# A change to a kernel

A Trainium2 kernel in raw Bass. Each change is traced through the code before it is run; then its result is given, and at the end why.

## The inputs

From the reference program:

~~~python
kernel_name = 'mk_dlrm_tower_d1_rec_r8_4579c4'
~~~

The reference program's inputs, by name, type and shape:

~~~text
dense_ctx: float32 [512, 16]
ids: int32 [512, 32]
tbl_0: float32 [12500, 256]
tbl_1: float32 [1250, 256]
tbl_2: float32 [1000, 256]
tbl_3: float32 [12500, 256]
tbl_4: float32 [1250, 256]
tbl_5: float32 [1000, 256]
tbl_6: float32 [12500, 256]
tbl_7: float32 [1250, 256]
tbl_8: float32 [1250, 256]
tbl_9: float32 [1000, 256]
tbl_10: float32 [1250, 256]
tbl_11: float32 [1250, 256]
tbl_12: float32 [1250, 256]
tbl_13: float32 [1000, 256]
tbl_14: float32 [1000, 256]
tbl_15: float32 [1250, 256]
tbl_16: float32 [1250, 256]
tbl_17: float32 [12500, 256]
tbl_18: float32 [12500, 256]
tbl_19: float32 [12500, 256]
tbl_20: float32 [1000, 256]
tbl_21: float32 [1000, 256]
tbl_22: float32 [1000, 256]
tbl_23: float32 [1250, 256]
tbl_24: float32 [1000, 256]
tbl_25: float32 [1250, 256]
tbl_26: float32 [1000, 256]
tbl_27: float32 [1250, 256]
tbl_28: float32 [1250, 256]
tbl_29: float32 [1000, 256]
tbl_30: float32 [1250, 256]
tbl_31: float32 [1000, 256]
W_top1: float32 [512, 512]
b_top1: float32 [512]
W_top2: float32 [512, 256]
b_top2: float32 [256]
W_top3: float32 [256, 1]
~~~

## The kernel

This version passes the check below. Lines that stand in the diff are not repeated here, as marked.

~~~python
import concourse.bass as bass
from concourse import mybir
from contextlib import ExitStack
FIELDS = 32
DIM = 256
BATCH = 512
CONTEXT = 16
HIDDEN1 = 512
HIDDEN2 = 256
P = 128
LANES = P // FIELDS
HALVES = DIM // P
BLOCK = P
GROUPS = BLOCK // LANES
BLOCKS = BATCH // BLOCK
PAIR = 2
PAIRS = GROUPS // PAIR
QUAD = 4
QUADS = GROUPS // QUAD
PER_QUAD = QUAD // PAIR
OCTET = 8
OCTETS = GROUPS // OCTET
PER_OCTET = OCTET // PAIR
COLS = FIELDS // (P // FIELDS)
# ... lines 25 to 35 stand in the diff
    int32 = mybir.dt.int32
    ALU = mybir.AluOpType
    ACT = mybir.ActivationFunctionType
    ctx = ExitStack()
    with ctx:
        def sb(name, shape, dt=fp32):
            return ctx.enter_context(nc.sbuf_tensor(name, shape, dt))
        def ps(name, shape):
            return ctx.enter_context(nc.psum_tensor(name, shape, fp32))
        def sem(name):
            return ctx.enter_context(nc.semaphore(name))
        ids_sb = sb("ids_sb", [P, 1 + BLOCKS * GROUPS], int32)
        rows_now = [sb(f"rows_now{half}", [P, REFILL], int32) for half in range(2)]
# ... lines 49 to 57 stand in the diff
        w3_sb = sb("w3_sb", [P, N2])
# ... lines 59 to 64 stand in the diff
        h2 = sb("h2", [P, N2, BLOCK])
        y = sb("y", [1, BATCH])
# ... lines 67 to 78 stand in the diff
        ident_set = sem("ident_set")
        gathered = [sem(f"gathered{s}") for s in range(GROUPS)]
        w1_in = sem("w1_in")
        w1c_in = sem("w1c_in")
        w2_in = sem("w2_in")
        w3_in = sem("w3_in")
# ... lines 85 to 100 stand in the diff
        y_done = sem("y_done")
# ... lines 102 to 108 stand in the diff
        stored = sem("stored")
        block = ctx.enter_context(nc.Block())
        @block.sync
        def _(sp):
            sp.dma_start(ids_sb[:, :], ids).then_inc(ids_in, 16)
            sp.dma_start(b1_sb[:, :], b1).then_inc(b1_in, 16)
            sp.dma_start(b2_sb[:, :], b2).then_inc(b2_in, 16)
            sp.dma_start(w3_sb[:, :], w3).then_inc(w3_in, 16)
            sp.dma_start(context_sb[:, :], context_t).then_inc(context_in, 16)
            sp.dma_start(w1c_sb[:, :], w1c).then_inc(w1c_in, 16)
            for i in range(W1_LOADS):
                sp.wait_ge(gathered[PAIR * (i + 1)], 16)
                planes = slice(i * COLS // W1_LOADS, (i + 1) * COLS // W1_LOADS)
                sp.dma_start(w1_sb[:, planes, :], w1[:, planes, :]).then_inc(w1_in, 16)
            sp.wait_ge(gathered[PAIR * (W1_LOADS + 1)], 16)
            sp.dma_start(w2_sb[:, :, :], w2.rearrange("(k p) m -> p k m", p=P)).then_inc(w2_in, 16)
            sp.wait_ge(y_copied, BLOCKS)
            sp.dma_start(out, y[:, :]).then_inc(stored, 16)
            sp.wait_ge(stored, 16)
        @block.gpsimd
        def _(pool):
            def gather(s):
                pool.indirect_dma_start(
                    emb[:, s, :], None, tables,
                    bass.IndirectOffsetOnAxis(ap=rows_now[s // REFILL][:, s % REFILL:s % REFILL + 1], axis=0),
                ).then_inc(gathered[s], 16)
            pool.memset(ident[:, :], 0.0).then_inc(ident_zero, 1)
            pool.wait_ge(ident_zero, 1)
            pool.affine_select(out=ident[:, :], in_=ident[:, :], compare_op=ALU.not_equal, fill=1.0,
                               base=0, pattern=[[-1, P]], channel_multiplier=1).then_inc(ident_set, 1)
            for s in range(GROUPS):
                if s % REFILL == 0:
                    pool.wait_ge(refilled[s // REFILL], 1)
                gather(s)
            with pool.Fori(1, BLOCKS) as t:
                for s in range(GROUPS):
                    if s % REFILL == 0:
                        pool.wait_ge(refilled[s // REFILL], t + 1)
                    if s % PAIR == 0:
                        pool.wait_ge(transposed, PAIRS * t + (s // PAIR + 1 - PAIRS))
# ... lines 149 to 167 stand in the diff
                for g in range(PAIR):
                    pe.wait_ge(gathered[PAIR * k + g], 16 * t + 16)
                    if g == 0 and not (first and k < 2):
                        pe.wait_ge(rest_set, PAIRS * t + (k - 1))
                    for h in range(HALVES):
                        done = nc.tensor.transpose(turned_ps[k % 2][:, g, h, :],
                                                   emb[:, PAIR * k + g, h * P:(h + 1) * P], ident[:, :])
                done.then_inc(transposed, 1)
            def dots(k, t, first_block=False):
                q, first = divmod(PAIR * k, QUAD)
                pe.wait_ge(rest_set, PAIRS * t + (k + 1))
                if first == 0 and not (first_block and q < 2):
                    pe.wait_ge(z_set, QUADS * t + (q - 1))
                for g in range(PAIR):
                    for h in range(HALVES):
                        parts_of_x = split[:, k % SPLIT_BUFS, g, h, :, :]
# ... lines 184 to 235 stand in the diff
                        done = nc.tensor.matmul(parts_ps[i][c * PART:(c + 1) * PART, :],
                                                z[:, j, q * PART:(q + 1) * PART],
                                                w1_sb[:, j, i * NARROW:(i + 1) * NARROW],
                                                start=(jj == 0), stop=(jj == COLS // PARTS - 1))
# ... lines 240 to 316 stand in the diff
            def columns(at):
                return slice(at, at + REFILL) if isinstance(at, int) else bass.ds(at, REFILL)
# ... lines 319 to 346 stand in the diff
                relu(h2[:, 0, :], h2_ps[0], b2_sb[:, 0:1]).then_inc(h2_dve, 1)
# ... lines 348 to 384 stand in the diff
            dve.wait_ge(ident_set, 1)
            nc.vector.tensor_reduce(fold[:, :], ident[:, :].rearrange("p (c s) -> p s c", c=PARTS),
                                    mybir.AxisListType.X, ALU.add).then_inc(fold_set, 1)
            dve.wait_ge(b1_in, 16)
            dve.wait_ge(b2_in, 16)
# ... lines 390 to 423 stand in the diff
                if not (first and q < 2):
                    act.wait_ge(z_set, QUADS * t + (q - 1))
                for lane in range(LANES):
                    of_lane = slice(lane * FIELDS, (lane + 1) * FIELDS)
# ... lines 428 to 465 stand in the diff
    i, j = np.triu_indices(FIELDS, k=1)
    at[(j // COLS) * FIELDS + i, j % COLS] = np.arange(len(i))
    at[(i // COLS) * FIELDS + j, i % COLS] = np.arange(len(i))
    return at
def kernel(**inputs):
    import numpy as np
    import concourse.bacc as bacc
    from concourse.bass_utils import run_bass_kernel_spmd
    tables = [np.asarray(inputs[f"tbl_{f}"]) for f in range(FIELDS)]
    first_row = np.concatenate([[0], np.cumsum([t.shape[0] for t in tables])[:-1]]).astype(np.int32)
    ids = np.asarray(inputs["ids"]).reshape(BLOCKS, OCTETS, LANES, OCTET, FIELDS)
    w1 = np.asarray(inputs["W_top1"])
    at = _pair_rows()
    w1_planes = np.zeros((P, COLS, HIDDEN1), w1.dtype)
    w1_planes[at >= 0] = w1[at[at >= 0]]
    arrays = {
        "ids": np.concatenate([np.tile(first_row, LANES).reshape(P, 1),
                               ids.transpose(2, 4, 0, 1, 3).reshape(P, BLOCKS * GROUPS)], axis=1),
        "tables": np.concatenate(tables, axis=0),
        "context_t": np.ascontiguousarray(np.asarray(inputs["dense_ctx"]).T),
        "w1": w1_planes,
        "w1c": np.ascontiguousarray(w1[-CONTEXT:]),
        "b1": np.ascontiguousarray(np.asarray(inputs["b_top1"]).reshape(N1, P).T),
        "w2": np.asarray(inputs["W_top2"]),
        "b2": np.ascontiguousarray(np.asarray(inputs["b_top2"]).reshape(N2, P).T),
        "w3": np.ascontiguousarray(np.asarray(inputs["W_top3"]).reshape(N2, P).T),
    }
    nc = bacc.Bacc("TRN2", target_bir_lowering=False, num_devices=1)
    args = [nc.dram_tensor(name, a.shape, mybir.dt.from_np(a.dtype), kind="ExternalInput").ap()
            for name, a in arrays.items()]
    out = nc.dram_tensor("y_out", (1, BATCH), mybir.dt.float32, kind="ExternalOutput").ap()
    dlrm_tower(nc, *args, out)
    r = run_bass_kernel_spmd(nc, [arrays], core_ids=[0])
    return r.results[0]["y_out"].reshape(BATCH, 1)
~~~

## The check

Each version is built for the chip and then run in the instruction-level simulator with its race detector on. The run must end, and the outputs must be finite and agree with the reference within bounds. A version can fail by a data race, a semaphore race, a deadlock, NaN or inf, wrong values, a read of memory that it has not written, or a refusal by the build. The simulator fills memory that was never written with NaN and refuses most reads of bytes that still belong to an earlier tile. The race detector takes semaphore waits and drains, with what follows from them, as order. Queue order serves between TensorE's matmuls and transposes, except in the row-tile case below; on another engine it does not order a compute instruction's write after an earlier compute instruction's read, whatever the distance. It also counts as data races, when nothing orders them, two engines on one PSUM bank and 32-partition quadrant, reads included; two matmuls from different row tiles of one tiling mode into one bank and quadrant; and two Pool instructions in which different Q7 cores both read or both write the same 16 partitions, the cores being counted from each operand's start partition. A wait on an engine's compute instruction covers its earlier compute instructions. Most reads of SBUF or PSUM bytes last written under another tensor's name are refused, padding included.

## Change 1, to the kernel above

~~~diff
--- before.py
+++ after.py
@@ -25,11 +25,11 @@
 N1 = HIDDEN1 // P
 N2 = HIDDEN2 // P
 SPLIT_BUFS = 4
-LAG = 2
 REFILL = GROUPS // 2
 PART = LANES * OCTET
 PARTS = P // PART
 NARROW = HIDDEN1 // 2
+FIRST_PARTS = PER_OCTET + 2
 W1_LOADS = 4
 def dlrm_tower(nc, ids, tables, context_t, w1, w1c, b1, w2, b2, w3, out):
     fp32 = mybir.dt.float32
@@ -49,9 +49,9 @@
         ident = sb("ident", [P, P])
         emb = sb("emb", [P, GROUPS, DIM])
         split = sb("split", [P, SPLIT_BUFS, PAIR, HALVES, 2, P], mybir.dt.float32r)
+        whole = sb("whole", [P, QUAD, HALVES, P])
         halved = sb("halved", [P, 2, QUAD, FIELDS])
         z = sb("z", [P, COLS, BLOCK])
-        z_before = sb("z_before", [P, COLS, BLOCK])
         w1_sb = sb("w1_sb", [P, COLS, HIDDEN1])
         w1c_sb = sb("w1c_sb", [CONTEXT, HIDDEN1])
         w2_sb = sb("w2_sb", [P, N1, HIDDEN2])
@@ -59,6 +59,7 @@
         b1_sb = sb("b1_sb", [P, N1])
         b2_sb = sb("b2_sb", [P, N2])
         context_sb = sb("context_sb", [CONTEXT, BATCH])
+        context_now = sb("context_now", [CONTEXT, BLOCK])
         fold = sb("fold", [P, PART])
         parts = [sb(f"parts{i}", [P, 2, NARROW]) for i in range(2)]
         h1 = sb("h1", [P, N1, BLOCK])
@@ -67,12 +68,11 @@
         turned_ps = [ps("turned_ps0", [P, PAIR, HALVES, P]), ps("turned_ps1", [P, PAIR, HALVES, P])]
         dots_ps = [ps(f"dots_ps{i}", [P, QUAD, 2, P]) for i in range(2)]
         tail_ps = [ps(f"tail_ps{i}", [P, 512]) for i in range(2)]
-        h1_ps = [tail_ps[n % 2][:, 0:BLOCK] for n in range(N1)]
+        parts_ps = [tail_ps[i][:, 0:NARROW] for i in range(2)]
+        folded_ps = [tail_ps[n // 2][:, NARROW + (n % 2) * PART:NARROW + (n % 2 + 1) * PART] for n in range(N1)]
+        late_folded_ps = [dots_ps[0][:, n, 0, 0:PART] for n in range(N1)]
         h2_ps = [tail_ps[m][:, 0:BLOCK] for m in range(N2)]
-        y_ps = tail_ps[0][0:1, BLOCK:2 * BLOCK]
-        parts_ps = [tail_ps[i][:, 0:NARROW] for i in range(2)]
-        folded_ps = [[dots_ps[q % 2][:, (n // 2) * (QUAD // 2) + n % 2, 0, 0:PART] for n in range(N1)]
-                     for q in range(OCTETS)]
+        y_ps = tail_ps[1][0:1, BLOCK:2 * BLOCK]
         ids_in = sem("ids_in")
         refilled = [sem("refilled0"), sem("refilled1")]
         ident_zero = sem("ident_zero")
@@ -85,16 +85,15 @@
         b1_in = sem("b1_in")
         b2_in = sem("b2_in")
         context_in = sem("context_in")
+        context_set = sem("context_set")
         transposed = sem("transposed")
         rounded = sem("rounded")
         rest_set = sem("rest_set")
         dotted = sem("dotted")
         halved_set = sem("halved_set")
         z_set = sem("z_set")
-        z_moved = sem("z_moved")
-        h1_done = sem("h1_done")
-        h1_dve = sem("h1_dve")
-        h1_act = sem("h1_act")
+        z_act = sem("z_act")
+        whole_set = sem("whole_set")
         h2_done = sem("h2_done")
         h2_dve = sem("h2_dve")
         h2_act = sem("h2_act")
@@ -102,7 +101,7 @@
         fold_set = sem("fold_set")
         parts_done = sem("parts_done")
         parts_set = [sem(f"parts_set{i}") for i in range(2)]
-        folded = sem("folded")
+        folded = [sem(f"folded{i}") for i in range(2)]
         folded_dve = sem("folded_dve")
         folded_act = sem("folded_act")
         y_copied = sem("y_copied")
@@ -149,19 +148,28 @@
                     if s % PAIR == 0:
                         pool.nop(nofuse=True)
                     gather(s)
-        def relu_step(k, last):
-            n, rest = (k - 4, 0) if last else divmod(k - 6, 2)
-            return n if 0 <= n < N1 and rest == 0 else None
-        def quad_step(k):
-            q, rest = divmod(k - LAG + 1, PER_QUAD)
-            return q - 1 if rest == 0 and q >= 1 else None
+        LAYER2 = FIRST_PARTS - 1
+        OUTPUT = LAYER2 + PER_OCTET
+        def octet_due(k, offset):
+            q, rest = divmod(k - FIRST_PARTS - offset, PER_OCTET)
+            return (None, None) if rest else (q % OCTETS, 1 if q < 0 else 0)
+        def due(k, offset, first, last):
+            q, back = octet_due(k, offset)
+            if q is None or k == PAIRS or (first and back) or (last and not back and q >= 2):
+                return []
+            return [(q, back)]
         def samples(t):
             return slice(t * BLOCK, (t + 1) * BLOCK) if isinstance(t, int) else bass.ds(t * BLOCK, BLOCK)
-        def octet_step(k, copy_parts, relu_folded):
-            if k in (12, 14):
-                copy_parts((k - 12) // 2)
-            if k in (13, 15):
-                relu_folded((k - 13) // 2)
+        def spread_whole(halve, lanes):
+            octet, place = divmod((QUADS - 1) * QUAD, OCTET)
+            for lane in lanes:
+                at_z = octet * PART + lane * OCTET + place
+                for c in range(P // FIELDS):
+                    at = lane * FIELDS + c * COLS
+                    dst = z[c * FIELDS:(c + 1) * FIELDS, :, at_z:at_z + QUAD]
+                    done = halve(dst.rearrange("p j g -> p g j"),
+                                 dots_ps[(QUADS - 1) % 2][lane * FIELDS:(lane + 1) * FIELDS, :, 0, at:at + COLS])
+            return done
         @block.tensor
         def _(pe):
             def transposes(k, t, first=False):
@@ -184,52 +192,26 @@
                         done = nc.tensor.matmul(dots_ps[q % 2][:, first + g, :, :], parts_of_x[:, 0, :],
                                                 parts_of_x, start=(h == 0), stop=(h == HALVES - 1))
                 done.then_inc(dotted, 1)
-            def first_layer(n, terms, before):
-                if n == 0 and 0 in terms:
-                    pe.wait_ge(z_moved, before + 1)
-                    pe.wait_ge(w1c_in, 16)
-                    pe.wait_ge(w1_in, 16 * W1_LOADS)
-                    pe.wait_ge(context_in, 16)
-                if n >= 2 and 0 in terms:
-                    pe.wait_ge((h1_dve, h1_act)[n % 2], N1 // 2 * before + n // 2)
-                for term in terms:
-                    if term < COLS:
-                        nc.tensor.matmul(h1_ps[n], w1_sb[:, term, n * P:(n + 1) * P], z_before[:, term, :],
-                                         start=(term == 0), stop=False)
-                    else:
-                        nc.tensor.matmul(h1_ps[n], w1c_sb[:, n * P:(n + 1) * P], context_sb[:, samples(before)],
-                                         start=False, stop=True).then_inc(h1_done, 1)
-            def second_layer(m):
-                pe.wait_ge(w2_in, 16)
-                for n in range(N1):
-                    done = nc.tensor.matmul(h2_ps[m], w2_sb[:, n, m * P:(m + 1) * P], h1[:, n, :],
-                                            start=(n == 0), stop=(n == N1 - 1))
-                done.then_inc(h2_done, 1)
-            def output(of):
-                pe.wait_ge(w3_in, 16)
-                for m in range(N2):
-                    pe.wait_ge((h2_dve, h2_act)[m], of + 1)
-                    done = nc.tensor.matmul(y_ps, w3_sb[:, m:m + 1], h2[:, m, :],
-                                            start=(m == 0), stop=(m == N2 - 1))
-                done.then_inc(y_done, 1)
-            def layers_step(k, t):
-                if 4 <= k < 4 + 2 * N1:
-                    n, half = divmod(k - 4, 2)
-                    first_layer(n, range(half * COLS // 2, COLS // 2 + half * (COLS // 2 + 1)), t - 1)
-                if k == 13:
-                    pe.wait_ge(h1_dve, N1 // 2 * t)
-                    pe.wait_ge(h1_act, N1 // 2 * t)
-                if k in (13, 14):
-                    second_layer(k - 13)
-                if k == 15:
-                    output(t - 1)
-            def octet_parts(q, i, t):
-                pe.wait_ge(z_set, QUADS * t + (QUADS // OCTETS) * (q + 1))
-                if q:
-                    pe.wait_ge(parts_set[i], q)
-                elif i == 0:
+            def whole_dots(groups):
+                for g in groups:
+                    for h in range(HALVES):
+                        x = whole[:, g, h, :]
+                        done = nc.tensor.matmul(dots_ps[(QUADS - 1) % 2][:, g, 0, :], x, x,
+                                                start=(h == 0), stop=(h == HALVES - 1))
+                return done
+            def octet_parts(q, i, t, first=False, elsewhere=False):
+                if i == 0:
+                    pe.wait_ge(z_set, QUADS * t + (QUADS // OCTETS) * (q + 1))
+                if q == 0 and i == 0:
+                    pe.wait_ge(context_set, t + 1)
+                if not (first and q == 0):
+                    pe.wait_ge(parts_set[i], OCTETS * t + q)
+                    if not elsewhere:
+                        pe.wait_ge((folded_dve, folded_act)[i], OCTETS * t + q)
+                if q == 0 and not first:
+                    pe.wait_ge((h2_dve, h2_act)[i], t)
+                if q == 1 and i == 1 and not first:
                     pe.wait_ge(y_copied, t)
-                at = t * BLOCK + q * PART
                 for jj in range(COLS // PARTS):
                     for c in range(PARTS):
                         j = c * (COLS // PARTS) + jj
@@ -240,77 +222,94 @@
                     for c in range(PARTS if jj == 0 else 0):
                         units = NARROW // PARTS
                         nc.tensor.matmul(parts_ps[i][c * PART:(c + 1) * PART, c * units:(c + 1) * units],
-                                         context_sb[:, at:at + PART],
+                                         context_now[:, q * PART:(q + 1) * PART],
                                          w1c_sb[:, i * NARROW + c * units:i * NARROW + (c + 1) * units],
                                          start=False, stop=False, skip_group_check=True)
                 done.then_inc(parts_done, 1)
-            def octet_fold(q, t):
-                pe.wait_ge(fold_set, 1)
-                pe.wait_ge(z_set, QUADS * t + (q + 5))
-                if q >= 2:
-                    pe.wait_ge(folded_dve, q - 1)
-                    pe.wait_ge(folded_act, q - 1)
-                for n in range(N1):
-                    i, first = divmod(n * P, NARROW)
-                    if first == 0:
-                        pe.wait_ge(parts_set[i], q + 1)
-                    done = nc.tensor.matmul(folded_ps[q][n], parts[i][:, q % 2, first:first + P], fold[:, :],
+            def octet_fold(q, i, t, to=folded_ps):
+                pe.wait_ge(parts_set[i], OCTETS * t + (q + 1))
+                for n in range(i * N1 // 2, (i + 1) * N1 // 2):
+                    done = nc.tensor.matmul(to[n], parts[i][:, q % 2, n % 2 * P:(n % 2 + 1) * P], fold[:, :],
                                             start=True, stop=True)
-                    if first + P == NARROW:
-                        done.then_inc(folded, 1)
-            def last_step(k, t):
-                if 3 <= k < 3 + N1:
-                    first_layer(k - 3, range(COLS + 1), t - 1)
-                if k == 8:
-                    pe.wait_ge(h1_dve, N1 // 2 * t)
-                    pe.wait_ge(h1_act, N1 // 2 * t)
-                if k in (8, 9):
-                    second_layer(k - 8)
-                if k == 10:
-                    output(t - 1)
-                if k in (11, 13):
-                    octet_parts((k - 11) // 2, 0, t)
-                    octet_parts((k - 11) // 2, 1, t)
-                if k in (12, 14):
-                    octet_fold((k - 12) // 2, t)
-            def last_dots(k, t):
-                if k in (12, 14):
-                    pe.wait_ge(folded_dve, (k - 10) // 2)
-                    pe.wait_ge(folded_act, (k - 10) // 2)
-                dots(k, t)
+                done.then_inc(folded[i], 1)
+            def second_layer(of):
+                pe.wait_ge(folded_dve, OCTETS * of + OCTETS)
+                for m in range(N2):
+                    for n in range(N1):
+                        if m == 0 and n == N1 // 2:
+                            pe.wait_ge(folded_act, OCTETS * of + OCTETS)
+                        done = nc.tensor.matmul(h2_ps[m], w2_sb[:, n, m * P:(m + 1) * P], h1[:, n, :],
+                                                start=(n == 0), stop=(n == N1 - 1))
+                    done.then_inc(h2_done, 1)
+            def output(of):
+                for m in range(N2):
+                    pe.wait_ge((h2_dve, h2_act)[m], of + 1)
+                    done = nc.tensor.matmul(y_ps, w3_sb[:, m:m + 1], h2[:, m, :],
+                                            start=(m == 0), stop=(m == N2 - 1))
+                done.then_inc(y_done, 1)
+            def block_of(t, steps=PAIRS, first=False, last=False):
+                for k in range(steps):
+                    transposes(k, t, first)
+                    if k:
+                        dots(k - 1, t, first)
+                    elif not first:
+                        dots(PAIRS - 1, t - 1)
+                    if first and k == FIRST_PARTS:
+                        pe.wait_ge(fold_set, 1)
+                        pe.wait_ge(w1_in, 16 * W1_LOADS)
+                        pe.wait_ge(w1c_in, 16)
+                    for q, back in due(k, 0, first, last):
+                        octet_parts(q, 0, t - back, first)
+                    for q, back in due(k, 1, first, last):
+                        octet_parts(q, 1, t - back, first)
+                        octet_fold(q, 0, t - back)
+                    for q, back in due(k, 2, first, last):
+                        octet_fold(q, 1, t - back)
+                    if k == LAYER2 and not first:
+                        second_layer(t - 1)
+                    if k == OUTPUT and not first:
+                        pe.wait_ge(folded_act, OCTETS * t + 1)
+                        output(t - 1)
+            def whole_transposes(g, bank):
+                for h in range(HALVES):
+                    done = nc.tensor.transpose(turned_ps[bank][:, g % PAIR, h, :],
+                                               emb[:, GROUPS - QUAD + g, h * P:(h + 1) * P], ident[:, :])
+                done.then_inc(transposed, 1)
             pe.wait_ge(ident_set, 1)
-            for k in range(PAIRS):
-                transposes(k, 0, first=True)
-                if k >= LAG:
-                    dots(k - LAG, 0, first_block=True)
+            block_of(0, first=True)
+            pe.wait_ge(w2_in, 16)
+            pe.wait_ge(w3_in, 16)
             with pe.Fori(1, BLOCKS - 1) as t:
-                for k in range(PAIRS):
-                    transposes(k, t)
-                    if k < LAG:
-                        dots(k - LAG + PAIRS, t - 1)
-                    else:
-                        dots(k - LAG, t)
-                    layers_step(k, t)
+                block_of(t)
             t = BLOCKS - 1
-            for k in range(PAIRS):
-                transposes(k, t)
-                if k < LAG:
-                    dots(k - LAG + PAIRS, t - 1)
-                else:
-                    last_dots(k - LAG, t)
-                last_step(k, t)
-            last_dots(PAIRS - 2, t)
+            block_of(t, PAIRS - 3, last=True)
+            transposes(PAIRS - 3, t)
+            dots(PAIRS - 4, t)
             octet_parts(2, 0, t)
-            last_dots(PAIRS - 1, t)
+            transposes(PAIRS - 2, t)
+            dots(PAIRS - 3, t)
+            pe.wait_ge(gathered[GROUPS - 2], 16 * BLOCKS)
+            pe.wait_ge(rest_set, PAIRS * t + (PAIRS - 2))
+            whole_transposes(2, 1)
+            pe.wait_ge(whole_set, 1)
+            pe.wait_ge(z_set, QUADS * BLOCKS - 2)
+            whole_dots((0, 1)).then_inc(dotted, 1)
+            pe.wait_ge(gathered[GROUPS - 1], 16 * BLOCKS)
+            whole_transposes(3, 0)
+            pe.wait_ge(whole_set, 2)
+            whole_dots((2,))
+            pe.wait_ge(whole_set, 3)
+            whole_dots((3,)).then_inc(dotted, 1)
             octet_parts(2, 1, t)
-            octet_parts(3, 0, t)
-            octet_parts(3, 1, t)
-            octet_fold(2, t)
-            octet_fold(3, t)
-            pe.wait_ge(folded_dve, OCTETS)
-            pe.wait_ge(folded_act, OCTETS)
-            for m in range(N2):
-                second_layer(m)
+            pe.wait_ge(z_set, QUADS * BLOCKS - 1)
+            octet_fold(2, 0, t, late_folded_ps)
+            pe.wait_ge(z_act, 1)
+            octet_parts(3, 0, t, elsewhere=True)
+            octet_parts(3, 1, t, elsewhere=True)
+            octet_fold(2, 1, t, late_folded_ps)
+            octet_fold(3, 0, t)
+            octet_fold(3, 1, t)
+            second_layer(t)
             output(t)
         @block.vector
         def _(dve):
@@ -319,28 +318,34 @@
             def refill(half, at):
                 nc.vector.tensor_scalar(rows_now[half][:, :], ids_sb[:, at], ids_sb[:, 0:1], None,
                                         ALU.add).then_inc(refilled[half], 1)
-            def spread(q, t):
-                dve.wait_ge(halved_set, QUADS * t + (q + 1))
+            def spread(q, t, lanes, first=False):
                 octet, place = divmod(q * QUAD, OCTET)
-                for lane in range(LANES):
-                    first = octet * PART + lane * OCTET + place
+                if 0 in lanes:
+                    dve.wait_ge(halved_set, QUADS * t + (q + 1))
+                    if place == 0 and not first:
+                        dve.wait_ge(parts_done, 2 * OCTETS * t + (2 * (octet + 1) - 2 * OCTETS))
+                for lane in lanes:
+                    at_z = octet * PART + lane * OCTET + place
                     for c in range(P // FIELDS):
                         at = lane * FIELDS + c * COLS
                         of_lane = slice(lane * FIELDS, (lane + 1) * FIELDS)
-                        dst = z[c * FIELDS:(c + 1) * FIELDS, :, first:first + QUAD]
+                        dst = z[c * FIELDS:(c + 1) * FIELDS, :, at_z:at_z + QUAD]
                         done = nc.vector.tensor_tensor(dst.rearrange("p j g -> p g j"),
                                                        dots_ps[q % 2][of_lane, :, 1, at:at + COLS],
                                                        halved[of_lane, q % 2, :, c * COLS:(c + 1) * COLS], ALU.add)
-                done.then_inc(z_set, 1)
+                if LANES - 1 in lanes:
+                    done.then_inc(z_set, 1)
             def relu(dst, src, bias):
                 return nc.vector.tensor_scalar(dst, src, bias, 0.0, ALU.add, ALU.max)
-            def copy_parts(q):
-                dve.wait_ge(parts_done, 2 * q + 1)
+            def copy_parts(q, t):
+                dve.wait_ge(parts_done, 2 * OCTETS * t + (2 * q + 1))
                 nc.vector.tensor_copy(parts[0][:, q % 2, :], parts_ps[0]).then_inc(parts_set[0], 1)
-            def relu_folded(q):
-                dve.wait_ge(folded, 2 * q + 1)
+            def relu_folded(q, t, first=False, src=folded_ps):
+                dve.wait_ge(folded[0], OCTETS * t + (q + 1))
+                if q == 0 and not first:
+                    dve.wait_ge(h2_done, N2 * t)
                 for n in range(N1 // 2):
-                    done = relu(h1[:, n, q * PART:(q + 1) * PART], folded_ps[q][n], b1_sb[:, n:n + 1])
+                    done = relu(h1[:, n, q * PART:(q + 1) * PART], src[n], b1_sb[:, n:n + 1])
                 done.then_inc(folded_dve, 1)
             def relu_second(t):
                 dve.wait_ge(h2_done, N2 * t + 1)
@@ -348,37 +353,44 @@
             def copy_y(t):
                 dve.wait_ge(y_done, t + 1)
                 nc.vector.tensor_copy(y[:, samples(t)], y_ps).then_inc(y_copied, 1)
-            def layers_step(k, t, last):
-                n = relu_step(k, last)
-                if n is not None and n % 2 == 0:
-                    dve.wait_ge(h1_done, N1 * (t - 1) + (n + 1))
-                    relu(h1[:, n, :], h1_ps[n], b1_sb[:, n:n + 1]).then_inc(h1_dve, 1)
-                if k == (9 if last else 14):
+            def set_context(t, first):
+                if first:
+                    dve.wait_ge(context_in, 16)
+                else:
+                    dve.wait_ge(parts_done, 2 * OCTETS * t)
+                nc.vector.tensor_copy(context_now[:, :], context_sb[:, samples(t)]).then_inc(context_set, 1)
+            def layers_step(k, t, first, last):
+                for q, back in due(k, 1, first, last):
+                    copy_parts(q, t - back)
+                for q, back in due(k, 2, first, last):
+                    relu_folded(q, t - back, first)
+                if k == LAYER2 + 1 and not first:
                     relu_second(t - 1)
-                if k == (11 if last else PAIRS):
+                if k == OUTPUT + 1 and not first:
                     copy_y(t - 1)
-            def block_of(t, first=False, last=False):
-                for k in range(PAIRS + 1):
+            def block_of(t, steps=PAIRS, first=False, last=False):
+                for k in range(steps):
                     if k == PAIRS // 2 + 1 and not last:
                         refill(0, columns(t * GROUPS + (1 + GROUPS)))
-                    if k == PAIRS and not last:
+                    layers_step(k, t, first, last)
+                    if k == LAYER2:
+                        set_context(t, first)
+                    dve.wait_ge(rounded, PAIRS * t + (k + 1))
+                    parts_of_x = split[:, k % SPLIT_BUFS, :, :, :, :]
+                    nc.vector.tensor_tensor(parts_of_x[:, :, :, 1, :], turned_ps[k % 2][:, :, :, :],
+                                            parts_of_x[:, :, :, 0, :].bitcast(fp32),
+                                            ALU.subtract).then_inc(rest_set, 1)
+                    if k == PAIRS - 1 and not last:
                         refill(1, columns(t * GROUPS + (1 + GROUPS + REFILL)))
-                    if not first:
-                        layers_step(k, t, last)
-                    if last:
-                        octet_step(k, copy_parts, relu_folded)
-                    if k < PAIRS:
-                        dve.wait_ge(rounded, PAIRS * t + (k + 1))
-                        parts_of_x = split[:, k % SPLIT_BUFS, :, :, :, :]
-                        nc.vector.tensor_tensor(parts_of_x[:, :, :, 1, :], turned_ps[k % 2][:, :, :, :],
-                                                parts_of_x[:, :, :, 0, :].bitcast(fp32),
-                                                ALU.subtract).then_inc(rest_set, 1)
-                    if k == LAG - 1 and not first:
-                        spread(QUADS - 1, t - 1)
-                    if quad_step(k) == 0 and not first:
-                        dve.wait_ge(z_moved, t)
-                    if quad_step(k) is not None:
-                        spread(quad_step(k), t)
+                    q, second = divmod(k - PER_QUAD, PER_QUAD)
+                    lanes = range(second * LANES // 2, (second + 1) * LANES // 2)
+                    if last and k == steps - 2:
+                        lanes = range(LANES)
+                    if q >= 0:
+                        if not (last and k == steps - 1):
+                            spread(q, t, lanes, first)
+                    elif not first:
+                        spread(QUADS - 1, t - 1, lanes, first)
             dve.wait_ge(ids_in, 16)
             refill(0, columns(1))
             refill(1, columns(1 + REFILL))
@@ -390,34 +402,41 @@
             block_of(0, first=True)
             with dve.Fori(1, BLOCKS - 1) as t:
                 block_of(t)
-            block_of(BLOCKS - 1, last=True)
-            spread(QUADS - 1, BLOCKS - 1)
-            copy_parts(3)
-            relu_folded(2)
-            relu_folded(3)
-            relu_second(BLOCKS - 1)
-            copy_y(BLOCKS - 1)
+            t = BLOCKS - 1
+            block_of(t, PAIRS - 2, last=True)
+            copy_parts(2, t)
+            spread(QUADS - 2, t, range(LANES))
+            dve.wait_ge(dotted, PAIRS * BLOCKS)
+            spread_whole(lambda dst, src: nc.vector.tensor_scalar(dst, src, 0.5, None, ALU.mult),
+                         range(LANES // 2)).then_inc(z_set, 1)
+            relu_folded(2, t, src=late_folded_ps)
+            copy_parts(3, t)
+            relu_folded(3, t)
+            relu_second(t)
+            copy_y(t)
         @block.scalar
         def _(act):
             def relu(dst, src, bias):
                 return nc.scalar.activation(dst, src, ACT.Relu, bias=bias)
-            def copy_parts(q, i=1):
-                act.wait_ge(parts_done, 2 * q + i + 1)
-                nc.scalar.copy(parts[i][:, q % 2, :], parts_ps[i]).then_inc(parts_set[i], 1)
-            def relu_folded(q):
-                act.wait_ge(folded, 2 * q + 2)
+            def copy_parts(q, t):
+                act.wait_ge(parts_done, 2 * OCTETS * t + (2 * q + 2))
+                nc.scalar.copy(parts[1][:, q % 2, :], parts_ps[1]).then_inc(parts_set[1], 1)
+            def relu_folded(q, t, first=False, src=folded_ps):
+                act.wait_ge(folded[1], OCTETS * t + (q + 1))
+                if q == 0 and not first:
+                    act.wait_ge(h2_done, N2 * t)
                 for n in range(N1 // 2, N1):
-                    done = relu(h1[:, n, q * PART:(q + 1) * PART], folded_ps[q][n], b1_sb[:, n:n + 1])
+                    done = relu(h1[:, n, q * PART:(q + 1) * PART], src[n], b1_sb[:, n:n + 1])
                 done.then_inc(folded_act, 1)
             def relu_second(t):
                 act.wait_ge(h2_done, N2 * t + 2)
                 relu(h2[:, 1, :], h2_ps[1], b2_sb[:, 1:2]).then_inc(h2_act, 1)
-            def layers_step(k, t, last):
-                n = relu_step(k, last)
-                if n is not None and n % 2 == 1:
-                    act.wait_ge(h1_done, N1 * (t - 1) + (n + 1))
-                    relu(h1[:, n, :], h1_ps[n], b1_sb[:, n:n + 1]).then_inc(h1_act, 1)
-                if k == (10 if last else 15):
+            def layers_step(k, t, first, last):
+                for q, back in due(k, 2, first, last):
+                    copy_parts(q, t - back)
+                for q, back in due(k, 3, first, last):
+                    relu_folded(q, t - back, first)
+                if k == LAYER2 + 1 and not first:
                     relu_second(t - 1)
             def halve(q, t, first=False):
                 act.wait_ge(dotted, PAIRS * t + PER_QUAD * (q + 1))
@@ -428,38 +447,43 @@
                     done = nc.scalar.activation(halved[of_lane, q % 2, :, :], dots_ps[q % 2][of_lane, :, 0, of_lane],
                                                 ACT.Copy, scale=0.5)
                 done.then_inc(halved_set, 1)
-            def block_of(t, first=False, last=False):
-                for k in range(PAIRS + 1):
-                    if not first:
-                        layers_step(k, t, last)
-                    if last:
-                        octet_step(k, copy_parts, relu_folded)
-                    if k < PAIRS:
-                        act.wait_ge(transposed, PAIRS * t + (k + 1))
-                        if k >= SPLIT_BUFS:
-                            act.wait_ge(dotted, PAIRS * t + (k - SPLIT_BUFS + 1))
-                        nc.scalar.copy(split[:, k % SPLIT_BUFS, :, :, 0, :], turned_ps[k % 2][:, :, :, :])\
-                            .then_inc(rounded, 1)
-                    if k == LAG - 1 and not first:
-                        halve(QUADS - 1, t - 1)
-                    if k == LAG and not first:
-                        act.wait_ge(z_set, QUADS * t)
-                        nc.scalar.copy(z_before[:, :, :], z[:, :, :]).then_inc(z_moved, 1)
-                    if quad_step(k) is not None:
-                        halve(quad_step(k), t, first)
+            def block_of(t, steps=PAIRS, first=False, last=False):
+                for k in range(steps):
+                    layers_step(k, t, first, last)
+                    act.wait_ge(transposed, PAIRS * t + (k + 1))
+                    if not (first and k < SPLIT_BUFS):
+                        act.wait_ge(dotted, PAIRS * t + (k - SPLIT_BUFS + 1))
+                    nc.scalar.copy(split[:, k % SPLIT_BUFS, :, :, 0, :], turned_ps[k % 2][:, :, :, :])\
+                        .then_inc(rounded, 1)
+                    if k % PER_QUAD == 0:
+                        if k:
+                            halve(k // PER_QUAD - 1, t, first)
+                        elif not first:
+                            halve(QUADS - 1, t - 1)
+            def copy_whole(groups, bank, count):
+                act.wait_ge(transposed, count)
+                at = groups[0] % PAIR
+                nc.scalar.copy(whole[:, groups[0]:groups[0] + len(groups), :, :],
+                               turned_ps[bank][:, at:at + len(groups), :, :]).then_inc(whole_set, 1)
             act.wait_ge(b1_in, 16)
             act.wait_ge(b2_in, 16)
             block_of(0, first=True)
             with act.Fori(1, BLOCKS - 1) as t:
                 block_of(t)
-            block_of(BLOCKS - 1, last=True)
-            copy_parts(2, 0)
-            halve(QUADS - 1, BLOCKS - 1)
-            copy_parts(2, 1)
-            copy_parts(3, 1)
-            relu_folded(2)
-            relu_folded(3)
-            relu_second(BLOCKS - 1)
+            t = BLOCKS - 1
+            block_of(t, PAIRS - 2, last=True)
+            copy_whole((0, 1), 0, PAIRS * BLOCKS - 1)
+            halve(QUADS - 2, t)
+            copy_whole((2,), 1, PAIRS * BLOCKS)
+            copy_whole((3,), 0, PAIRS * BLOCKS + 1)
+            act.wait_ge(dotted, PAIRS * BLOCKS)
+            spread_whole(lambda dst, src: nc.scalar.activation(dst, src, ACT.Copy, scale=0.5),
+                         range(LANES // 2, LANES)).then_inc(z_act, 1)
+            copy_parts(2, t)
+            copy_parts(3, t)
+            relu_folded(2, t, src=late_folded_ps)
+            relu_folded(3, t)
+            relu_second(t)
 def _pair_rows():
     import numpy as np
     at = -np.ones((P, COLS), np.int64)
~~~

### Trace

1. Diff, in order.
- Constants: `LAG` goes, `FIRST_PARTS` = 4+2 = 6 arrives.
- SBUF: `z_before` (4 KiB a partition) goes; `whole` (4 KiB) and `context_now` (512 B) arrive.
- PSUM: `h1_ps` goes; `folded_ps` moves into `tail_ps` columns 256-319; `late_folded_ps` lies in `dots_ps[0]`; `y_ps` moves from `tail_ps[0]` to `tail_ps[1]`.
- Semaphores: `z_moved` and the `h1_*` set go; `context_set`, `z_act`, `whole_set` and two `folded` arrive.
- Schedule helpers: `due`, `spread_whole`, `LAYER2` = 5, `OUTPUT` = 9.
- PE: partial sums by octet in every block, a new tail with `whole_dots`.
- DVE: `spread` by half the lanes, `set_context`, new tail.
- ACT: `copy_whole`, half of `spread_whole`, no `z_before` copy.

2. Space. PSUM: `turned_ps` 2 banks, `dots_ps` 2×2, `tail_ps` 2, in all 8 of 8, as before. SBUF grows by about 512 B. Nothing here.

3. Schedule of `due`. Offset 0 gives octet 0 at k=6, 1 at 10, 2 at 14, and octet 3 of the block before at k=2. Offset 1 gives k=7, 11, 15, and 3 (back). Offset 2 gives k=8, 12, then 0 and 4 (back). Offset 3 (ACT) gives 9, 13, then 1 and 5 (back). With `first` the back entries drop out; with `last` octets 2 and 3 are left to the hand-written tail. Every octet comes once per block on each engine.

4. z is now single-buffered. Can a spread overwrite z before its reader ends? `dve.wait_ge(parts_done, 2 * OCTETS * t + (2 * (octet + 1) - 2 * OCTETS))`: for t=1, octet 0 it asks 2, both halves of octet 0 in block 0. For t=3, octet 3 it asks 24, all of block 2. Closed by that wait. In the other direction, `octet_parts(0, 0, t)` waits `z_set` 8t+2. DVE finishes quad 1 at k=5 (`divmod(3, 2)` = (1, 1), lanes 2-3), and PE asks at k=6.

5. `dots_ps` reuse and progress. Quad 2 begins with `dots(4)` at PE k=5 and waits `z_set` 8t+1, which DVE gives at k=3; that step needs `halve(0)`, issued by ACT at k=2 on `dotted` 16t+2, given at PE k=2. No cycle. ACT halves one buffer while DVE reads the other or follows `halved_set`.

6. `context_now`: written by DVE at k=5, by `set_context`, after `context_in` or `parts_done` 8t. Its first reader waits `context_set` t+1. Covered both ways.

7. Steady tail banks, t=1. `second_layer(0)` at k=5 waits `folded_dve` 4 (DVE k=4) and, before n=2 of m=0, `folded_act` 4 (ACT k=5, before its own copy). h2 goes into `tail_ps[0]` and `tail_ps[1]` columns 0-127. `octet_parts(0, i, 1)` then waits `(h2_dve, h2_act)[i]` at 1, so both relus have left before the banks are rewritten. `relu_folded(0, t)` waits `h2_done` 2t before overwriting h1.

8. `output(0)` at k=9 of block 1: `y_ps` now shares `tail_ps[1]` with the ACT reads. `pe.wait_ge(folded_act, OCTETS * t + 1)` puts ACT's relu of octet 0 first, and that follows its earlier waits. DVE's `copy_y` at k=10 is followed by `octet_parts(1, 1, t)` at k=11, which waits `y_copied` t. The steady case holds.

9. Last block, whole quad. `transposed` counts: 48+15 = 63, then 64, 65, as `copy_whole` asks. `whole_transposes(2, 1)` reuses bank 1 after `rest_set` 62 (DVE k=13); `whole_transposes(3, 0)` reuses bank 0 after `whole_set` 1. `whole_dots` writes `dots_ps[1]` after `z_set` 30; DVE at k=12 (`steps - 2`) spreads all lanes of quad 5, giving 24+6 = 30. `dotted` ends 63, 64. Each `whole` plane is written by ACT before its matmul, through `whole_set` 1, 2, 3.

10. `spread_whole`: DVE reads lanes 0-1 of `dots_ps[1]`, partitions 0-63, and ACT lanes 2-3, partitions 64-127. Same banks, different quadrants, which the Trainium skill's PSUM page says is clean. The z columns are disjoint (28+lane·... in octet 3 start at 96+8·lane+4). Both follow `dotted` 64, hence block 2's reads on PE. Half of the full product, with each pair in two places of `w1_planes`, gives the right value.

11. Correction of notation in step 10: the columns are 100, 108, 116, 124, four wide each; disjoint as said.

12. Late folds. `octet_fold(2, 0)` writes `dots_ps[0]` after `z_set` 31, quad 6's spread. n=0,1 are in its first bank and n=2,3 in its second, so DVE's relu does not meet `octet_fold(2, 1)`. `octet_parts(3, i, elsewhere=True)` needs only `parts_set[i]` 15: DVE's copy precedes spread 6, ACT's copy follows `spread_whole`. `z_act` 1 and `z_set` 32 cover z. DVE order (relu 2, copy 3, relu 3) matches PE order. No cycle.

13. Final `second_layer(3)` waits `folded_dve` 16 and `folded_act` 16, so both tail banks are free. It gives `h2_done` 7 after m=0 and 8 after m=1.

14. Final `output(3)` follows directly. Does the m=0 matmul wait for ACT? ACT runs `act.wait_ge(h2_done, N2 * t + 2)`, that is 8, then `relu(h2[:, 1, :], h2_ps[1], ...)`, reading `tail_ps[1][:, 0:BLOCK]` on all partitions. PE's m=0 turn has only `pe.wait_ge((h2_dve, h2_act)[m], of + 1)` with m=0, so `h2_dve` 4. It writes `y_ps = tail_ps[1][0:1, BLOCK:2 * BLOCK]`, partition 0, quadrant 0 of the very same 2 KiB bank.

15. Is there an indirect edge? `h2_dve` 4 comes from DVE, which waited `h2_done` 7 and nothing from ACT's second relu. The wait on `h2_act` 4 stands only before m=1. The `folded_act` wait of step 8 is in `block_of`, not in the tail, and would speak of an earlier ACT relu anyway. So PE's write and ACT's read are unordered. Disjoint columns do not help: the Trainium skill's PSUM page reports a collision for a TensorE write with a ScalarE read on one bank and quadrant at disjoint columns too. In the old text `y_ps` lay in `tail_ps[0]`, beside `h2_ps[0]`, whose reader is DVE, the one that m=0 waits for.

16. Timing agrees: ACT's read starts at `h2_done` 8, just as PE leaves the m=1 matmuls and reaches `output`, with DVE's relu already under way since 7.

17. Weighing. The counts, the banks elsewhere and the z reuse close. The one open pair is `y_ps` against `h2_ps[1]` in the last block; it lacks any ordering edge on every schedule. The forecast is a data race of the bank-conflict kind.

Verdict before the run: it fails with a data race (chance of passing: 5 in 100).

### Result

The version failed with a data race.

~~~text
PsumBankConflict: PSUM bank conflict (core 0): Activation READ(tail_ps1) and the earlier PE WRITE(tail_ps1) both use PSUM bank 7, partitions 0-31, and nothing orders them: the earlier instruction is PE instruction #999 and engine Activation is only synchronized with PE instructions through #998.
Prior Instruction I-1503 :  PE Matmult wait:S[h2_dve]>=4 out=[dt.float32@tail_ps1_set+128:[[512, 1], [1, 128]]] in=[dt.float32@h2_set:[[256, 128], [1, 128]], dt.float32@w3_sb_set:[[2, 128], [1, 1]]] start_tensor_calc=True stop_tensor_calc=False tile_size=(128, 32) tile_position=(0, 0) 
Current Instruction I-2661 : ACT Activation wait:S[h2_done]>=8 out=[dt.float32@h2_set+128:[[256, 128], [1, 128]]] in=[dt.float32@tail_ps1_set:[[512, 128], [1, 128]], dt.float32@b2_sb_set+1:[[2, 128], [1, 1]], 1, 0] func=ActivationFunctionType.Relu  update:S[h2_act]++1
~~~

## Trying a fix

Steps 14 and 15 already found it: PE instruction #999 (I-1503, waiting only for `h2_dve` 4) writes `y_ps` in bank 7, and I-2661 is ACT's second relu, covered through #998. The final `output(t)` must follow `h2_act` 4; `block_of` already has its order.

~~~diff
--- before.py
+++ after.py
@@ -311,4 +311,5 @@
             octet_fold(3, 1, t)
             second_layer(t)
+            pe.wait_ge(h2_act, BLOCKS)
             output(t)
         @block.vector
~~~

The new wait puts ACT's last read of `tail_ps[1]` before the m=0 matmul. ACT reaches 4 on `h2_act` after `h2_done` 8, which `second_layer(t)` has given before the wait, so no cycle arises. No space or count changes. `copy_y` follows `y_done` and thereby ACT's read as well. The remaining risk is a fault hidden behind this one: a later check or wrong values from the halved whole dots, though the race came near the end. Chance of passing: 93 in 100.

The patched version passed the check.

The run confirms that the missing order was the only fault the check found; the patched version was not run on a chip. The one wait cures the fault. It gives up the overlap of the last m=0 matmul with ACT's second relu, which the shared bank forbids anyway. The later wait for `h2_act` before m=1 is now redundant in the tail. The same wait inside `output`, ahead of its loop and for `of + 1`, would be another place to mend.

## Why change 1 failed

The deciding rule is one bank and quadrant, even at disjoint columns; it comes from the check and the Trainium skill's PSUM page. Before the change `y_ps` lay in `tail_ps[0]`, beside `h2_ps[0]`, whose reader DVE is the one m=0 waits for.

On a chip. That page measured `PSUM_COLLISION` and wrong reads when a TensorE write overlaps a ScalarE read, so a chip is harmed where the two overlap; this kernel was not run on one.

The trace in hindsight. Steps 14 and 15 decided it, and both hold. Recounting the octet schedule, `transposed` 63 to 65, `z_set` 30 to 32 and `dotted` 64 agrees with the code. The loose column note in step 10 is put right in step 11: 100, 108, 116, 124. Step 16's timing is a guess, and the finding does not need it. The passing of the patched version, which adds one wait in the tail, settles for the checker the closures of steps 4 to 13. No second fault showed.

To carry over. When a change moves a PSUM result into another tile's bank, list every other engine that reads or writes that bank in the same quadrants, and check that the writer's first instruction, not only a later turn of its loop, is ordered against each of those accesses, by its own wait or through another. Check hand-written tails apart from the loop body, whose extra waits they may lack.
